# A change to a kernel

A Trainium2 kernel in Tile. Each change is traced through the code before it is run; then its result is given, and at the end why.

## The inputs

From the reference program:

~~~python
kernel_name = 'mk_adaln_d1_jaxref_r8_f4a0f6'
~~~

The reference program's inputs, by name, type and shape:

~~~text
L0_attn_x: float32 [2, 1024, 256]
L0_attn_Wq: float32 [256, 2048]
L0_attn_bq: float32 [2048]
L0_attn_Wk: float32 [256, 2048]
L0_attn_bk: float32 [2048]
L0_attn_Wv: float32 [256, 2048]
L0_attn_bv: float32 [2048]
L0_attn_Wo: float32 [2048, 256]
L0_attn_bo: float32 [256]
L0_ffn_wq_gate: int32 [704, 256]
L0_ffn_s_gate: float32 [704]
L0_ffn_wq_up: int32 [704, 256]
L0_ffn_s_up: float32 [704]
L0_ffn_wq_down: int32 [256, 704]
L0_ffn_s_down: float32 [256]
L0_c: float32 [2, 256]
L0_wmod: float32 [256, 1536]
~~~

## The kernel

This version passes the check below.

~~~python
from contextlib import ExitStack
import numpy as np
import concourse.bass as bass
import concourse.tile as tile
from concourse import mybir
from concourse.bass import ts
from concourse.masks import make_identity
from concourse._compat import with_exitstack
F32 = mybir.dt.float32
I32 = mybir.dt.int32
AF = mybir.ActivationFunctionType
ALU = mybir.AluOpType
PSUM = bass.MemoryType.PSUM
P = 128
B, S, D = 2, 1024, 256
H, DH = 16, 128
HID = 704
NT = S // P
KC = D // P
HG = 2
NG = H // HG
NF = (HID + P - 1) // P
QB = 512
NB = S // QB
EPS = 1e-5
ZERO_POINT = 128.0
SCALE = DH ** -0.5
MASKED = -1e37
FLT_MAX = float(np.finfo(np.float32).max)
@with_exitstack
def adaln_block(ctx: ExitStack, tc: tile.TileContext, a, cos_d, sin_d, out):
    nc = tc.nc
    pool = lambda name, bufs, **k: ctx.enter_context(tc.tile_pool(name=name, bufs=bufs, **k))
    const = pool("const", 1)
    small = pool("small", 6)
    xnp = pool("xn", 4)
    fpool = pool("f", 2)
    ps_a = pool("ps_a", 2, space=PSUM)
    ps_o = pool("ps_o", 1, space=PSUM)
    ps_y = pool("ps_y", 1, space=PSUM)
    ps_sc = pool("ps_sc", 2, space=PSUM)
    x = [const.tile([P, NT, D], F32, name=f"x{b}") for b in range(B)]
    x_d = a["L0_attn_x"]
    rows = xnp.tile([P, D], F32, tag="xn", name="rows")[:48, :P]
    rows_s = const.tile([2 + 2 * NF, P], F32, name="rows_s")
    row_c = xnp.tile([P, D], F32, tag="xn", name="row_c")[: B * KC, :P]
    R_BQ, R_BK, R_BV = 0, 16, 32
    R_SD, R_SG, R_SU = 0, 2, 2 + NF
    full = (HID // P) * P
    wmod = fpool.tile([P, KC, 6 * D], F32, tag="f", name="wmod")
    def load_wmod(eng, c0, c1):
        for k in range(KC):
            eng.dma_start(wmod[:, k, c0:c1], a["L0_wmod"][k * P : (k + 1) * P, c0:c1])
    nc.scalar.dma_start(row_c, a["L0_c"].rearrange("b (k p) -> (b k) p", p=P))
    load_wmod(nc.scalar, 0, 2 * D)
    for t in range(NT):
        nc.sync.dma_start(x[0][:, t, :], x_d[0, ts(t, P), :])
    ident = const.tile([P, P], F32, name="ident")
    make_identity(nc, ident)
    ones = const.tile([P, P], F32, name="ones")
    nc.gpsimd.memset(ones, 1.0)
    warm = const.tile([P, 1], F32, name="warm")
    nc.scalar.activation(warm, ones[:, :1], AF.Silu)
    for r, name in ((R_BQ, "L0_attn_bq"), (R_BK, "L0_attn_bk"), (R_BV, "L0_attn_bv")):
        nc.scalar.dma_start(rows[r : r + H, :], a[name].rearrange("(h p) -> h p", p=P))
    eps_t = const.tile([P, 1], F32, name="eps_t")
    nc.gpsimd.memset(eps_t, EPS)
    mask = const.tile([P, NT, P], F32, name="mask")
    nc.gpsimd.memset(mask, 0.0)
    nc.gpsimd.affine_select(
        out=mask[:, NT - 1, :],
        in_=mask[:, NT - 1, :],
        compare_op=ALU.is_ge,
        fill=MASKED,
        base=0,
        pattern=[[-1, P]],
        channel_multiplier=1,
    )
    nc.gpsimd.memset(rows_s, 0.0)
    cols = const.tile([P, 48], F32, name="cols")
    cols_s = const.tile([P, 2 + 2 * NF], F32, name="cols_s")
    modT = const.tile([P, 4, KC, B], F32, name="modT")
    gate = {
        (n, b): const.tile([P, D], F32, name=f"g{n}{b}") for n in ("a", "b") for b in range(B)
    }
    bo_bc = const.tile([P, D], F32, name="bo_bc")
    bvacc = const.tile([P, D], F32, name="bvacc")
    sc = const.tile([P, B, KC], F32, name="sc")
    def modulation(which):
        pm = ps_a.tile([P, 512], F32, tag="a", name=f"pm{which}")
        for n in range(2):
            m = 3 * (which // 2) + n
            for f in range(KC):
                at = (n * KC + f) * B
                for k in range(KC):
                    nc.tensor.matmul(
                        pm[:, at : at + B],
                        wmod[:, k, m * D + f * P : m * D + (f + 1) * P],
                        sc[:, :, k],
                        start=(k == 0),
                        stop=(k == KC - 1),
                    )
        nc.vector.tensor_copy(
            modT[:, which : which + 2].rearrange("p n f b -> p (n f b)"), pm[:, : 2 * KC * B]
        )
        nc.vector.tensor_scalar(modT[:, which + 1], modT[:, which + 1], 1.0, None, ALU.add)
    sc_bcs = []
    def gates(n, b):
        if not sc_bcs:
            t = fpool.tile([P, B, KC, P], F32, tag="f", name="sc_bc")
            for b_ in range(B):
                for k in range(KC):
                    nc.gpsimd.tensor_scalar(t[:, b_, k, :], ones, sc[:, b_, k : k + 1], None, ALU.mult)
            sc_bcs.append(t)
        m = {"a": 2, "b": 5}[n]
        pg = ps_a.tile([P, 512], F32, tag="a", name=f"pg_{n}{b}")
        for k in range(KC):
            nc.tensor.matmul(
                pg[:, :D],
                sc_bcs[0][:, b, k, :],
                wmod[:, k, m * D : (m + 1) * D],
                start=(k == 0),
                stop=(k == KC - 1),
            )
        sgn = xnp.tile([P, D], F32, tag="xn", name=f"sgn_{n}{b}")
        nc.vector.tensor_scalar(sgn, pg[:, :D], 0.0, 2.0, ALU.is_ge, ALU.mult)
        mag = xnp.tile([P, D], F32, tag="xn", name=f"mag_{n}{b}")
        nc.vector.tensor_scalar(mag, pg[:, :D], -1.0, None, ALU.mult)
        nc.vector.scalar_tensor_tensor(mag, pg[:, :D], 0.25, mag, ALU.max, ALU.max)
        nc.vector.scalar_tensor_tensor(gate[n, b], sgn, -1.0, mag, ALU.add, ALU.mult)
    def turn_rows(src, name):
        n = src.shape[0]
        pt = ps_a.tile([P, 512], F32, tag="a", name=f"pt_{name}")
        nc.tensor.transpose(pt[:, :n], src, ident[:n, :n])
        return pt[:, :n]
    hpool = pool("hT", 1)
    wpool = pool("w", 2)
    vpool = pool("v", 2)
    qkpool = pool("qk", 2)
    rot = pool("rot", 2)
    ppool = pool("p", 3)
    ptpool = pool("pT", 1)
    opool = pool("attnT", 2)
    cos_t = hpool.tile([P, S], F32, tag="cs0", name="cos_t")
    sin_t = hpool.tile([P, S], F32, tag="cs1", name="sin_t")
    stats = {}
    def ln_stats(b, name, t):
        if t == 0:
            stats[b, name] = (
                small.tile([P, NT, 2], F32, tag="mv", name=f"mv_{name}{b}", bufs=2),
                small.tile([P, NT], F32, tag="rstd", name=f"rstd_{name}{b}", bufs=2),
            )
        st = small.tile([P, 6], F32, tag="st", name=f"st_{name}{b}_{t}")
        nc.vector.bn_stats(st, x[b][:, t, :])
        nc.vector.bn_aggr(stats[b, name][0][:, t, :], st)
    def ln_rstd(b, name, t0, t1):
        mv, rstd = stats[b, name]
        nc.scalar.activation(rstd[:, t0:t1], mv[:, t0:t1, 1], AF.Sqrt, bias=eps_t)
        nc.vector.reciprocal(rstd[:, t0:t1], rstd[:, t0:t1])
    xns = {}
    def ln_scale(b, name, blk):
        mv, rstd = stats[b, name]
        for t in range(4 * blk, 4 * blk + 4):
            xn = xnp.tile([P, D], F32, tag="xn", name=f"xn_{name}{b}_{t}")
            nc.vector.tensor_scalar(
                xn, x[b][:, t, :], mv[:, t, 0:1], rstd[:, t : t + 1], ALU.subtract, ALU.mult
            )
            xns[b, name, t] = xn
    def ln_turn(b, name, blk, which, dest):
        for f in range(KC):
            pt = ps_a.tile([P, 512], F32, tag="a", name=f"ptx_{name}{b}_{blk}_{f}")
            for j in range(4):
                nc.tensor.transpose(
                    pt[:, ts(j, P)], xns[b, name, 4 * blk + j][:, ts(f, P)], ident
                )
            nc.vector.tensor_scalar(
                dest[:, f, :],
                pt,
                modT[:, which + 1, f, b : b + 1],
                modT[:, which, f, b : b + 1],
                ALU.mult,
                ALU.add,
            )
    wT = {n: const.tile([P, KC, HID], F32, name=f"w{n}T") for n in ("gate", "up")}
    wdT = [const.tile([P, NF, D], F32, name=f"wdT{b}") for b in range(B)]
    deqs = {}
    def ffn_weight_load(n, r_s):
        raw = fpool.tile([P, NF, D], I32, tag="f", name=f"raw_{n}")
        src = a[f"L0_ffn_wq_{n}"]
        nc.scalar.dma_start(raw[:, : NF - 1, :], src[:full].rearrange("(c p) d -> p c d", p=P))
        nc.scalar.dma_start(raw[: HID - full, NF - 1, :], src[full:])
        deq = fpool.tile([P, NF, D], F32, tag="f", name=f"deq_{n}")
        for c in range(NF):
            m = min(P, HID - c * P)
            nc.gpsimd.tensor_scalar(
                deq[:m, c, :],
                raw[:m, c, :],
                -ZERO_POINT,
                cols_s[:m, r_s + c : r_s + c + 1],
                ALU.add,
                ALU.mult,
            )
        deqs[n] = deq
    def ffn_weight_turn(n, k):
        for c0, c1 in ((0, 4), (4, NF)):
            pt = ps_a.tile([P, 512], F32, tag="a", name=f"ptw_{n}{k}{c0}")
            for c in range(c0, c1):
                m = min(P, HID - c * P)
                nc.tensor.transpose(
                    pt[:, (c - c0) * P : (c - c0) * P + m], deqs[n][:m, c, ts(k, P)], ident[:m, :m]
                )
            w = min(c1 * P, HID) - c0 * P
            nc.scalar.copy(wT[n][:, k, c0 * P : c0 * P + w], pt[:, :w])
    def ffn_down_load():
        raw = fpool.tile([P, KC, HID], I32, tag="f", name="raw_down")
        nc.scalar.dma_start(raw, a["L0_ffn_wq_down"].rearrange("(k p) h -> p k h", p=P))
        deq = fpool.tile([P, KC, NF * P], F32, tag="f", name="deq_down")
        nc.gpsimd.memset(deq[:, :, HID:], 0.0)
        for k in range(KC):
            nc.gpsimd.tensor_scalar(
                deq[:, k, :HID],
                raw[:, k, :],
                -ZERO_POINT,
                cols_s[:, R_SD + k : R_SD + k + 1],
                ALU.add,
                ALU.mult,
            )
        deqs["down"] = deq
    def ffn_down_turn(c0):
        pt = ps_a.tile([P, 512], F32, tag="a", name=f"ptw_down{c0}")
        for c in range(c0, c0 + 2):
            for k in range(KC):
                nc.tensor.transpose(
                    pt[:, (c - c0) * D + k * P : (c - c0) * D + (k + 1) * P],
                    deqs["down"][:, k, ts(c, P)],
                    ident,
                )
        for b in range(B):
            nc.vector.tensor_tensor(
                wdT[b][:, c0 : c0 + 2, :],
                pt.rearrange("p (c d) -> p c d", c=2),
                gate["b", b].unsqueeze(1).to_broadcast([P, 2, D]),
                ALU.mult,
            )
    hT = {}
    def load_proj(b, g):
        w = {}
        for n in ("q", "k", "v"):
            t = wpool.tile([P, KC, HG * DH], F32, tag=f"w{n}", name=f"w{n}_{b}{g}")
            nc.sync.dma_start(
                t, a[f"L0_attn_W{n}"][:, ts(g, HG * DH)].rearrange("(k p) n -> p k n", p=P)
            )
            w[n] = t
        weights[b, g] = w
    def load_out(b, g):
        t = wpool.tile([P, HG, D], F32, tag="wo", name=f"wo_{b}{g}")
        nc.sync.dma_start(
            t, a["L0_attn_Wo"][ts(g, HG * DH), :].rearrange("(h p) d -> p h d", p=P)
        )
        if b == 0:
            for h in range(HG):
                c = R_BV + g * HG + h
                bw = small.tile([P, D], F32, tag="bw", name=f"bw_{g}{h}", bufs=2)
                nc.gpsimd.tensor_scalar(bw, t[:, h, :], cols[:, c : c + 1], None, ALU.mult)
                nc.gpsimd.tensor_tensor(bvacc, bvacc, bw, ALU.add)
        for h in range(HG):
            nc.gpsimd.tensor_tensor(t[:, h, :], t[:, h, :], gate["a", b], ALU.mult)
        weights[b, g]["o"] = t
    gbo = {}
    def bias_row():
        pb = ps_y.tile([P, 512], F32, tag="y", name="pbias")
        nc.tensor.matmul(pb[:, :D], ones, bvacc, start=True, stop=True)
        nc.vector.tensor_tensor(bo_bc, pb[:, :D], bo_bc, ALU.add)
        for b in range(B):
            gbo[b] = const.tile([P, D], F32, name=f"gbo{b}")
            nc.gpsimd.tensor_tensor(gbo[b], gate["a", b], bo_bc, ALU.mult)
    def add_bias(b, t):
        nc.gpsimd.tensor_tensor(x[b][:, t, :], x[b][:, t, :], gbo[b], ALU.add)
    vs, qks, outs, dens, rdens, probs, pTs = {}, {}, {}, {}, {}, {}, {}
    weights = {}
    def project_v(b, g, t):
        if t == 0:
            vs[b, g] = vpool.tile([P, NT, HG * DH], F32, tag="v", name=f"v_{b}{g}")
        pv = ps_a.tile([P, 512], F32, tag="a", name=f"pv_{b}{g}{t}")
        for j in range(2):
            n, r = divmod(t + j, QB // P)
            for k in range(KC):
                nc.tensor.matmul(
                    pv[:, ts(j, HG * DH)],
                    hT[b, n][:, k, ts(r, P)],
                    weights[b, g]["v"][:, k, :],
                    start=(k == 0),
                    stop=(k == KC - 1),
                )
        nc.scalar.copy(vs[b, g][:, t : t + 2, :].rearrange("p t d -> p (t d)"), pv)
    def project_qk(u, s, n):
        b, g, h = u
        head = g * HG + h
        if n == 0:
            qks[u, s] = qkpool.tile([P, S], F32, tag=f"{s}T", name=f"{s}T_{b}{g}{h}")
        dst = qks[u, s]
        pq = ps_a.tile([P, 512], F32, tag="a", name=f"p{s}_{b}{g}{h}{n}")
        for k in range(KC):
            nc.tensor.matmul(
                pq,
                weights[b, g][s][:, k, ts(h, DH)],
                hT[b, n][:, k, :],
                start=(k == 0),
                stop=(k == KC - 1),
            )
        c = (R_BQ if s == "q" else R_BK) + head
        sl, half = ts(n, QB), DH // 2
        r1 = rot.tile([P, QB], F32, tag="r1", name=f"r1_{s}{b}{g}{h}{n}")
        for to, of in ((slice(0, half), slice(half, DH)), (slice(half, DH), slice(0, half))):
            nc.scalar.activation(r1[to], pq[of], AF.Identity, bias=cols[of, c : c + 1])
        nc.vector.scalar_tensor_tensor(
            dst[:, sl], pq, cols[:, c : c + 1], cos_t[:, sl], ALU.add, ALU.mult
        )
        nc.gpsimd.tensor_tensor(r1, r1, sin_t[:, sl], ALU.mult)
        nc.gpsimd.tensor_tensor(dst[:, sl], dst[:, sl], r1, ALU.add)
    def score(u, i):
        b, g, h = u
        tag = f"{b}{g}{h}{i}"
        qT, kT = qks[u, "q"], qks[u, "k"]
        L = (i + 1) * P
        if i == 0:
            dens[u] = small.tile([P, NT], F32, tag="den", name=f"den_{tag}", bufs=3)
            rdens[u] = small.tile([P, NT], F32, tag="rden", name=f"rden_{tag}", bufs=3)
        ps = ps_sc.tile([P, S], F32, tag="sc", name=f"ps_{tag}")
        for c in range(0, L, 512):
            e = min(L, c + 512)
            nc.tensor.matmul(ps[:, c:e], qT[:, ts(i, P)], kT[:, c:e], start=True, stop=True)
        nmax = small.tile([P, 1], F32, tag="nmax", name=f"nmax_{tag}")
        nc.vector.tensor_tensor_reduce(
            ps[:, :L],
            ps[:, :L],
            mask[:, NT - 1 - i :, :].rearrange("p t k -> p (t k)"),
            -SCALE,
            FLT_MAX,
            ALU.add,
            ALU.min,
            nmax,
        )
        return ps, nmax
    def expo(u, i, ps, nmax):
        b, g, h = u
        tag = f"{b}{g}{h}{i}"
        L = (i + 1) * P
        p = ppool.tile([P, S], F32, tag="p", name=f"p_{tag}")
        nc.scalar.activation(
            p[:, :L], ps[:, :L], AF.Exp, bias=nmax, scale=-1.0, accum_out=dens[u][:, i : i + 1]
        )
        probs[u, i] = p
    t32 = [const.tile([P, 4, 4, 4 * (j + 1), 32], F32, name=f"t32_{j}") for j in range(NB)]
    def turned(u, i):
        b, g, h = u
        blk, j = divmod(i, 4)
        p = probs.pop((u, i))
        nc.vector.transpose(
            t32[blk][:, :, j, : i + 1, :].rearrange("p c k b -> p k c b"),
            p[:, : (i + 1) * P].rearrange("p (k c a) -> p k c a", c=4, a=32),
        )
        if j < 3:
            return
        pT = ptpool.tile(
            [P, 4, 4, 4 * (blk + 1), 32], F32, tag=f"pT{blk}", name=f"pT_{b}{g}{h}{blk}"
        )
        pTs[u, blk] = pT
        for c in range(4):
            for r in range(4):
                nc.sync.dma_start(pT[ts(c, 32), r], t32[blk][ts(r, 32), c])
    pos = {}
    def values(u, blk, k0, k1):
        b, g, h = u
        if blk == 0 and k0 == 0:
            outs[u] = opool.tile([P, S], F32, tag="o", name=f"o_{b}{g}{h}")
        if k0 == 0:
            pos[u, blk] = ps_o.tile([P, 512], F32, tag="o", name=f"po_{b}{g}{h}{blk}")
        po = pos[u, blk]
        last = 4 * blk + 3
        pT = pTs[u, blk].rearrange("p r i k b -> p i r k b")
        for k in range(k0, k1):
            off = max(0, k - 4 * blk)
            nc.tensor.matmul(
                po[:, off * P :],
                vs[b, g][:, k, ts(h, DH)],
                pT[:, off:, :, k, :],
                start=(k == 0),
                stop=(k == last),
            )
        if k1 == last + 1:
            nc.scalar.copy(outs[u][:, ts(blk, QB)], po)
    def project_out(u, t):
        b, g, h = u
        if t % 4 == 0:
            nc.vector.reciprocal(rdens[u][:, t : t + 4], dens[u][:, t : t + 4])
        py = ps_y.tile([P, 512], F32, tag="y", name=f"py_{b}{g}{h}{t}")
        nc.tensor.matmul(
            py[:, :D], outs[u][:, ts(t, P)], weights[b, g]["o"][:, h, :], start=True, stop=True
        )
        nc.vector.scalar_tensor_tensor(
            x[b][:, t, :], py[:, :D], rdens[u][:, t : t + 1], x[b][:, t, :], ALU.mult, ALU.add
        )
    h2s, gTs = {}, {}
    def new_h2(b, blk):
        tag = (f"hT{blk}", f"cs{blk}")[b]
        h2s[b, blk] = hpool.tile([P, KC, QB], F32, tag=tag, name=f"h2_{b}{blk}")
        return h2s[b, blk]
    def hidden(b, blk, c):
        if c == 0:
            gTs[b, blk] = fpool.tile([P, NF, QB], F32, tag="f", name=f"gT_{b}{blk}")
        m = min(P, HID - c * P)
        pg = ps_sc.tile([P, S], F32, tag="sc", name=f"pgu_{b}{blk}{c}")
        for j, n in enumerate(("gate", "up")):
            for k in range(KC):
                nc.tensor.matmul(
                    pg[:m, ts(j, QB)],
                    wT[n][:, k, c * P : c * P + m],
                    h2s[b, blk][:, k, :],
                    start=(k == 0),
                    stop=(k == KC - 1),
                )
        sg = ppool.tile([P, QB], F32, tag="p", name=f"sg_{b}{blk}{c}")
        nc.scalar.activation(sg[:m], pg[:m, :QB], AF.Silu)
        nc.vector.tensor_tensor(gTs[b, blk][:m, c, :], sg[:m], pg[:m, QB:], ALU.mult)
    def down(b, blk, j):
        t = blk * 4 + j
        pd = ps_y.tile([P, 512], F32, tag="y", name=f"pd_{b}{t}")
        for c in range(NF):
            m = min(P, HID - c * P)
            nc.tensor.matmul(
                pd[:, :D],
                gTs[b, blk][:m, c, ts(j, P)],
                wdT[b][:m, c, :],
                start=(c == 0),
                stop=(c == NF - 1),
            )
        yo = rot.tile([P, D], F32, tag="r1", name=f"yo_{b}{t}")
        nc.vector.tensor_tensor(yo, pd[:, :D], x[b][:, t, :], ALU.add)
        nc.sync.dma_start(out[b, ts(t, P), :], yo)
    units = [(b, g, h) for b in range(B) for g in range(NG) for h in range(HG)]
    N = len(units)
    def extras(n, i):
        if n == 0 and i in (4, 6):
            gates("a", i // 2 - 2)
            if i == 4:
                load_out(0, 0)
        if n == 1 and i in (1, 4):
            gates("b", i // 4)
        if n == 1 and i == 7:
            modulation(2)
        if n == 2 and i == 1:
            nc.vector.tensor_copy(cols_s, turn_rows(rows_s, "rows_s"))
        if n == 2 and i == 4:
            nc.gpsimd.dma_start(
                x[1], x_d[1].rearrange("(t p) d -> p t d", p=P)
            )
        if n == 3 and i == 2:
            ffn_weight_load("gate", R_SG)
        if n == 4 and i in (1, 5):
            ffn_weight_turn("gate", i // 4)
        if n == 5 and i == 2:
            ffn_weight_load("up", R_SU)
        if n == 6 and i in (1, 5):
            ffn_weight_turn("up", i // 4)
        if n == 7 and i == 2:
            ffn_down_load()
        if n == 8 and i in (1, 3, 5):
            ffn_down_turn(i - 1)
        if n == 13:
            ln_stats(1, "a", i)
        if n == 14 and i == 1:
            ln_rstd(1, "a", 0, NT)
        if n == 14 and i in (3, 6):
            ln_scale(1, "a", i // 3 - 1)
        if n == 14 and i in (5, 7):
            blk = i // 2 - 2
            hT[1, blk] = hpool.tile([P, KC, QB], F32, tag=f"hT{blk}", name=f"hT1_{blk}")
            ln_turn(1, "a", blk, 0, hT[1, blk])
        if n == 14 and i == 2:
            bias_row()
        if n == 15:
            add_bias(0, i)
        if n == 20:
            add_bias(1, i)
        if n == 28:
            ln_stats(0, "b", i)
        if n == 29 and i == 1:
            ln_rstd(0, "b", 0, NT)
        if n == 30 and i in (4, 6):
            ln_scale(0, "b", i // 2 - 2)
        if n == 30 and i in (5, 7):
            blk = i // 2 - 2
            ln_turn(0, "b", blk, 2, new_h2(0, blk))
    with tc.manual_schedule():
        load_proj(0, 0)
        for t_d, t in ((cos_d, cos_t), (sin_d, sin_t)):
            nc.scalar.dma_start(t[:, :QB], t_d[:, :QB])
        pc = turn_rows(row_c, "row_c")
        nc.scalar.activation(sc.rearrange("p b k -> p (b k)"), pc, AF.Silu)
        modulation(0)
        nc.vector.tensor_copy(cols, turn_rows(rows, "rows"))
        for blk in range(NB):
            hT[0, blk] = hpool.tile([P, KC, QB], F32, tag=f"hT{blk}", name=f"hT0_{blk}")
            for t in range(4 * blk, 4 * blk + 4):
                ln_stats(0, "a", t)
            ln_rstd(0, "a", 4 * blk, 4 * blk + 4)
            ln_scale(0, "a", blk)
            ln_turn(0, "a", blk, 0, hT[0, blk])
            for s in ("q", "k"):
                project_qk(units[0], s, blk)
            if blk == 0:
                for t_d, t in ((cos_d, cos_t), (sin_d, sin_t)):
                    nc.sync.dma_start(t[:, QB:], t_d[:, QB:])
                load_wmod(nc.sync, 2 * D, 6 * D)
        for t in (0, 2):
            project_v(0, 0, t)
        nc.gpsimd.memset(bvacc, 0.0)
        for t in t32:
            nc.gpsimd.memset(t, 0.0)
        nc.gpsimd.dma_start(rows_s[R_SD : R_SD + 2, :], a["L0_ffn_s_down"].rearrange("(k p) -> k p", p=P))
        for r, name in ((R_SG, "L0_ffn_s_gate"), (R_SU, "L0_ffn_s_up")):
            nc.gpsimd.dma_start(rows_s[r : r + NF - 1, :], a[name][:full].rearrange("(k p) -> k p", p=P))
            nc.gpsimd.dma_start(
                rows_s[r + NF - 1 : r + NF, : HID - full],
                a[name][full:].rearrange("(k p) -> k p", k=1),
            )
        nc.gpsimd.dma_start(
            bo_bc, a["L0_attn_bo"].rearrange("(o d) -> o d", o=1).to_broadcast([P, D])
        )
        for n, u in enumerate(units):
            b, g, h = u
            prev = units[n - 1] if n else None
            nxt = units[n + 1] if n + 1 < N else None
            nb, ng = (b, g + 1) if g + 1 < NG else (b + 1, 0)
            more = nb < B
            for i in range(NT):
                ps, nmax = score(u, i)
                if i >= 1:
                    turned(u, i - 1)
                elif prev:
                    turned(prev, NT - 1)
                expo(u, i, ps, nmax)
                if i < 4 and n > 1:
                    project_out(units[n - 2], 4 + i)
                if i >= 4 and prev:
                    project_out(prev, i - 4)
                if i in (1, 3, 4, 6) and nxt:
                    project_qk(nxt, *{1: ("q", 0), 3: ("k", 0), 4: ("q", 1), 6: ("k", 1)}[i])
                if i in (5, 6) and prev:
                    values(prev, 1, 4 * (i - 5), 4 * (i - 4))
                if i == 7:
                    values(u, 0, 0, 4)
                if i in (0, 2):
                    if h == 0:
                        project_v(b, g, 4 + i)
                    elif more:
                        project_v(nb, ng, i)
                extras(n, i)
                if i == 3 and h == 0 and more:
                    load_proj(nb, ng)
                if i == 5 and h == 1 and more:
                    load_out(nb, ng)
        u, prev = units[-1], units[-2]
        turned(u, 7)
        for c in range(4):
            hidden(0, 0, c)
            project_out(prev, 4 + c)
            project_out(u, c)
        values(u, 1, 0, 8)
        hidden(0, 0, 4)
        for t in range(4, NT):
            project_out(u, t)
            if t == 5:
                hidden(0, 0, 5)
        hidden(0, 1, 0)
        for t in range(NT):
            ln_stats(1, "b", t)
        ln_rstd(1, "b", 0, NT)
        ln_scale(1, "b", 0)
        for c in range(1, NF):
            hidden(0, 1, c)
            if c < 5:
                down(0, 0, c - 1)
        ln_turn(1, "b", 0, 2, new_h2(1, 0))
        ln_scale(1, "b", 1)
        for c in range(NF):
            hidden(1, 0, c)
            if c in (1, 2, 3, 4):
                down(0, 1, c - 1)
        ln_turn(1, "b", 1, 2, new_h2(1, 1))
        for c in range(NF):
            hidden(1, 1, c)
            if c in (1, 2, 3, 4):
                down(1, 0, c - 1)
        for j in range(4):
            down(1, 1, j)
_INS = [
    "L0_attn_x", "L0_attn_Wq", "L0_attn_bq", "L0_attn_Wk", "L0_attn_bk", "L0_attn_Wv",
    "L0_attn_bv", "L0_attn_Wo", "L0_attn_bo", "L0_ffn_wq_gate", "L0_ffn_s_gate",
    "L0_ffn_wq_up", "L0_ffn_s_up", "L0_ffn_wq_down", "L0_ffn_s_down", "L0_c", "L0_wmod",
]
def _rotary_tables():
    f = np.float32
    inv = f(1.0) / f(10000.0) ** (np.arange(0, DH, 2, dtype=f) / f(DH))
    pos = np.outer(np.arange(S, dtype=f), inv).T
    cos, sin = np.cos(pos), np.sin(pos)
    return (
        np.ascontiguousarray(np.concatenate([cos, cos]).astype(f)),
        np.ascontiguousarray(np.concatenate([-sin, sin]).astype(f)),
    )
def kernel(**inputs):
    import concourse.bacc as bacc
    from concourse.bass_utils import run_bass_kernel_spmd
    nc = bacc.Bacc(
        "TRN2", target_bir_lowering=False, num_devices=1, dynamic_dma_scratch_size=4096
    )
    arrays, args = {}, {}
    def given(name, v):
        v = np.ascontiguousarray(v)
        arrays[name] = v
        return nc.dram_tensor(name, v.shape, mybir.dt.from_np(v.dtype), kind="ExternalInput").ap()
    for name in _INS:
        args[name] = given(f"in_{name}", inputs[name])
    cos, sin = _rotary_tables()
    cos_d, sin_d = given("rotary_cos", cos), given("rotary_sin", sin)
    out = nc.dram_tensor("out_0", (B, S, D), F32, kind="ExternalOutput").ap()
    with tile.TileContext(nc) as tc:
        adaln_block(tc, args, cos_d, sin_d, out)
    r = run_bass_kernel_spmd(nc, [arrays], core_ids=[0])
    return r.results[0]["out_0"]
~~~

## The check

Each version is built for the chip and then run in the instruction-level simulator with its race detector on. The run must end, and the outputs must be finite and agree with the reference within bounds. A version can fail by a data race, a semaphore race, a deadlock, NaN or inf, wrong values, a read of memory that it has not written, or a refusal by the build. The simulator fills memory that was never written with NaN and refuses most reads of bytes that still belong to an earlier tile. Tile gives a tile its slot at its first write; tiles of one tag take their slots in the order in which the code first writes them, while other ready work may be reordered; a deadlock over slots is found when the kernel is built.

## Change 1, to the kernel above

~~~diff
--- before.py
+++ after.py
@@ -100,8 +100,12 @@
                         start=(k == 0),
                         stop=(k == KC - 1),
                     )
+        pms[which] = pm
+    pms = {}
+    def shift_scale(which):
         nc.vector.tensor_copy(
-            modT[:, which : which + 2].rearrange("p n f b -> p (n f b)"), pm[:, : 2 * KC * B]
+            modT[:, which : which + 2].rearrange("p n f b -> p (n f b)"),
+            pms[which][:, : 2 * KC * B],
         )
         nc.vector.tensor_scalar(modT[:, which + 1], modT[:, which + 1], 1.0, None, ALU.add)
     sc_bcs = []
@@ -153,13 +157,14 @@
         st = small.tile([P, 6], F32, tag="st", name=f"st_{name}{b}_{t}")
         nc.vector.bn_stats(st, x[b][:, t, :])
         nc.vector.bn_aggr(stats[b, name][0][:, t, :], st)
-    def ln_rstd(b, name, t0, t1):
+    def ln_sqrt(b, name, t0, t1):
         mv, rstd = stats[b, name]
         nc.scalar.activation(rstd[:, t0:t1], mv[:, t0:t1, 1], AF.Sqrt, bias=eps_t)
-        nc.vector.reciprocal(rstd[:, t0:t1], rstd[:, t0:t1])
     xns = {}
     def ln_scale(b, name, blk):
         mv, rstd = stats[b, name]
+        sl = ts(blk, 4)
+        nc.vector.reciprocal(rstd[:, sl], rstd[:, sl])
         for t in range(4 * blk, 4 * blk + 4):
             xn = xnp.tile([P, D], F32, tag="xn", name=f"xn_{name}{b}_{t}")
             nc.vector.tensor_scalar(
@@ -449,6 +454,7 @@
             gates("b", i // 4)
         if n == 1 and i == 7:
             modulation(2)
+            shift_scale(2)
         if n == 2 and i == 1:
             nc.vector.tensor_copy(cols_s, turn_rows(rows_s, "rows_s"))
         if n == 2 and i == 4:
@@ -470,7 +476,7 @@
         if n == 13:
             ln_stats(1, "a", i)
         if n == 14 and i == 1:
-            ln_rstd(1, "a", 0, NT)
+            ln_sqrt(1, "a", 0, NT)
         if n == 14 and i in (3, 6):
             ln_scale(1, "a", i // 3 - 1)
         if n == 14 and i in (5, 7):
@@ -486,7 +492,7 @@
         if n == 28:
             ln_stats(0, "b", i)
         if n == 29 and i == 1:
-            ln_rstd(0, "b", 0, NT)
+            ln_sqrt(0, "b", 0, NT)
         if n == 30 and i in (4, 6):
             ln_scale(0, "b", i // 2 - 2)
         if n == 30 and i in (5, 7):
@@ -498,21 +504,31 @@
             nc.scalar.dma_start(t[:, :QB], t_d[:, :QB])
         pc = turn_rows(row_c, "row_c")
         nc.scalar.activation(sc.rearrange("p b k -> p (b k)"), pc, AF.Silu)
+        for t in range(4):
+            ln_stats(0, "a", t)
+        ln_sqrt(0, "a", 0, 4)
         modulation(0)
-        nc.vector.tensor_copy(cols, turn_rows(rows, "rows"))
+        pr = turn_rows(rows, "rows")
+        for t in range(4, 6):
+            ln_stats(0, "a", t)
+        ln_scale(0, "a", 0)
         for blk in range(NB):
             hT[0, blk] = hpool.tile([P, KC, QB], F32, tag=f"hT{blk}", name=f"hT0_{blk}")
-            for t in range(4 * blk, 4 * blk + 4):
-                ln_stats(0, "a", t)
-            ln_rstd(0, "a", 4 * blk, 4 * blk + 4)
-            ln_scale(0, "a", blk)
-            ln_turn(0, "a", blk, 0, hT[0, blk])
-            for s in ("q", "k"):
-                project_qk(units[0], s, blk)
-            if blk == 0:
-                for t_d, t in ((cos_d, cos_t), (sin_d, sin_t)):
-                    nc.sync.dma_start(t[:, QB:], t_d[:, QB:])
-                load_wmod(nc.sync, 2 * D, 6 * D)
+        shift_scale(0)
+        nc.vector.tensor_copy(cols, pr)
+        ln_turn(0, "a", 0, 0, hT[0, 0])
+        for s in ("q", "k"):
+            project_qk(units[0], s, 0)
+        for t in range(6, NT):
+            ln_stats(0, "a", t)
+        ln_sqrt(0, "a", 4, NT)
+        ln_scale(0, "a", 1)
+        ln_turn(0, "a", 1, 0, hT[0, 1])
+        for t_d, t in ((cos_d, cos_t), (sin_d, sin_t)):
+            nc.sync.dma_start(t[:, QB:], t_d[:, QB:])
+        load_wmod(nc.sync, 2 * D, 6 * D)
+        for s in ("q", "k"):
+            project_qk(units[0], s, 1)
         for t in (0, 2):
             project_v(0, 0, t)
         nc.gpsimd.memset(bvacc, 0.0)
@@ -576,7 +592,7 @@
         hidden(0, 1, 0)
         for t in range(NT):
             ln_stats(1, "b", t)
-        ln_rstd(1, "b", 0, NT)
+        ln_sqrt(1, "b", 0, NT)
         ln_scale(1, "b", 0)
         for c in range(1, NF):
             hidden(0, 1, c)
~~~

### Trace

1. The hunks, in the order of the diff.
- `modulation`: the two VectorE instructions leave it. It now ends in `pms[which] = pm`; a new `shift_scale(which)` reads `pms[which]` (PSUM tag "a", two slots) and writes `modT`.
- `ln_rstd` becomes `ln_sqrt`: only the Sqrt on `rstd[:, t0:t1]` stays.
- `ln_scale`: gains an in-place reciprocal on `rstd[:, ts(blk, 4)]`.
- `extras`, n == 1: `shift_scale(2)` follows `modulation(2)`.
- `extras`, n == 14 and n == 29: renamed calls.
- Prologue: statistics, Sqrt, rows transpose and scaling move ahead of `shift_scale(0)` and the `cols` copy. The `blk` loop is unrolled; both hT tiles are named first; the sync loads of the second table halves and of `wmod` move after the second `ln_turn`.
- Tail: renamed call for (1, "b").

2. Names. `pms[which] = pm` stands at body depth inside `modulation`, after its loops, and `pms = {}` follows in the enclosing function. Both closures are called only later, within `tc.manual_schedule()`, so the dict exists. `modulation(0)` precedes `shift_scale(0)` and `modulation(2)` directly precedes `shift_scale(2)`. The old name `ln_rstd` was called at four places: the prologue loop, n == 14, n == 29 and the tail. All four are replaced.

3. PSUM tag "a", two slots. First writes in code order are pt_row_c, pm0, pt_rows, ptx 0_0, ptx 0_1, then the projections.
- pt_row_c takes slot 0, and its only reader is the Silu into `sc`.
- pm0 takes slot 1 and stays live until `shift_scale(0)`.
- pt_rows needs a slot while pm0 is still unread. Does that starve it? The Silu that frees slot 0 is written earlier, and it waits on the `row_c` transpose and that load. `modulation(0)` on TensorE also needs `sc` from it, so slot 0 comes free before pt_rows is reached.
- ptx 0_0 needs slot 1, freed by the copy in `shift_scale(0)`; ptx 0_1 needs slot 0, freed by `nc.vector.tensor_copy(cols, pr)`.
Between pt_rows and these, nothing else takes tag "a": `ln_stats` and `ln_scale` use no PSUM. At most two tiles are live at once.

4. Can the engine queues close a cycle there? VectorE now runs: stats 0..3, stats 4..5, reciprocal 0:4, four scalings, `shift_scale(0)`, `cols`, two `ln_turn` evacuations. ScalarE runs Silu, then Sqrt on 0:4. TensorE runs the row_c transpose, modulation, the rows transpose, then the ptx transposes.
The first VectorE wait is on the x loads; the reciprocal waits on the Sqrt, which waits on `bn_aggr` 0..3, already earlier on VectorE, and on the Silu. The Silu waits on TensorE's first transpose, which waits on no VectorE instruction in the list. TensorE's first wait on VectorE is for the scaled tiles and the two freed slots, all of which precede the evacuations. Every edge points backwards in the written order.

5. SBUF tag "xn", four slots. `row_c` is written first and then `rows`, leaving two. `ln_scale(0, "a", 0)` writes four tiles. Is `rows` still held by a later reader when the fourth tile wants its slot? `pr = turn_rows(rows, "rows")` now stands before `ln_scale(0, "a", 0)`; the `cols` copy that remains later reads PSUM `pr`, not `rows`. The row_c transpose is earlier still. So the two slots are freed by TensorE work that does not depend on the scalings. Had the rows transpose stayed after the scalings this would have been the deadlock, but the printed order avoids it.
For `ln_scale(0, "a", 1)` the four slots belong to the block 0 tiles; their last readers are the eight transposes of `ln_turn(0, "a", 0, ...)`, written before. Those transposes wait on slots freed by earlier VectorE instructions, so VectorE stalling here does not hold them up.

6. Statistics. `ln_stats(0, "a", 0)` creates mv and rstd once, at t == 0. The trips cover t = 0..3, 4..5, and 6..7: eight in all, none repeated. `ln_sqrt(0, "a", 0, 4)` reads mv 0..3, written. `ln_sqrt(0, "a", 4, NT)` reads mv 4..7, after t = 6, 7.
The "st" tag has six slots, each read by the very next `bn_aggr` on VectorE.

7. Reciprocal counts. `sl` is 0:4 for blk 0 and 4:8 for blk 1, an SBUF fp32 slice, the same operand kind as before. Could a half be inverted twice or not at all?
- (0, a): Sqrt 0:4, reciprocal 0:4, then Sqrt 4:8, reciprocal 4:8.
- (1, a): Sqrt 0:8 at n = 14 i = 1; `i // 3 - 1` gives blk 0 at i = 3 and blk 1 at i = 6.
- (0, b): Sqrt 0:8 at n = 29; `i // 2 - 2` gives 0 at i = 4 and 1 at i = 6, in n = 30.
- (1, b): Sqrt in the tail, `ln_scale` 0 and then 1, with the second before its `ln_turn`.
Each half is inverted exactly once, before the scalings that read it in the same call. The same-engine read of rstd just after its write needs a semaphore by the Trainium skill's VectorE page; these are Tile-tracked tiles, so Tile supplies that wait.

8. First reads of `modT` and `cols`. `ln_turn(0, "a", 0, ...)` reads modT rows 0 and 1, and `shift_scale(0)` is written before it. `project_qk` reads `cols` as bias; the copy precedes it. For which = 2, `shift_scale(2)` runs at n = 1, far ahead of the n = 30 read. The pm2 tile is read before the next tag "a" tiles need its slot, since the copy is issued immediately.

9. Moved loads. `cos_t[:, QB:]` and `sin_t[:, QB:]` are now written after the second `ln_turn`, but before `project_qk(units[0], s, 1)`, the first reader of columns 512..1023. Block 0 reads only 0..511, loaded on the scalar queue before the transpose of `row_c`. `wmod` columns 512..1535 are first read by `gates("a", 0)` at n = 0 i = 4, after their load; `modulation(0)` reads only columns 0..511. Key tiles for both blocks exist before `project_v`, which reads blk 0 for t = 0..3.

10. PSUM sharing. pm0 and pt_rows sit in different two-slot tiles, each its own bank. TensorE writes pt_rows while VectorE touches only SBUF, and the later PSUM reads are ordered by tile dependencies. The groups in pm0 run one after another, as written in the unchanged loop, so no `first_mm` clears a group still open.

11. No fault was found. The riskiest place is the four-slot "xn" tag with the rows transpose against the early scalings, together with pm0 held across pt_rows; `pr = turn_rows(rows, "rows")` before `ln_scale(0, "a", 0)` closes it. The arithmetic is unchanged, only regrouped. The forecast is that the version passes.

Verdict before the run: it passes the check (chance of passing: 94 in 100).

### Result

The version passed the check. It also gave the right result on a Trainium2 chip.

## Why change 1 passed

A near version deadlocked:

~~~text
DeadlockException: Deadlock detected!
Tile xn_a0_3_208 (needed by I-209, InstTensorScalarPtr from kernel.py::170) is waiting for a slot of tag 'xn' of pool 'xn' (bufs=4); all of that tag's slots are held by rows_81, xn_a0_0_202, xn_a0_1_204, xn_a0_2_206.
If the tiles on a line above must be live at the same time, raise bufs= for their tag or give some of them another tag.
  line 643, in kernel: with tile.TileContext(nc) as tc:
~~~

From that version to this one:

~~~diff
--- before.py
+++ after.py
@@ -509,4 +509,5 @@
         ln_sqrt(0, "a", 0, 4)
         modulation(0)
+        pr = turn_rows(rows, "rows")
         for t in range(4, 6):
             ln_stats(0, "a", t)
@@ -515,6 +516,6 @@
             hT[0, blk] = hpool.tile([P, KC, QB], F32, tag=f"hT{blk}", name=f"hT0_{blk}")
         shift_scale(0)
+        nc.vector.tensor_copy(cols, pr)
         ln_turn(0, "a", 0, 0, hT[0, 0])
-        nc.vector.tensor_copy(cols, turn_rows(rows, "rows"))
         for s in ("q", "k"):
             project_qk(units[0], s, 0)
~~~

The tight place is tag "xn" of a pool with four slots. `row_c` and `rows` are both xn tiles, and `ln_scale(0, "a", 0)` now writes four more before `shift_scale(0)`. All four stay live until the transposes in `ln_turn(0, "a", 0, 0, hT[0, 0])`, so `rows` has to be released without help from that `ln_turn`. The line `pr = turn_rows(rows, "rows")`, placed before the scaling, does this: the last reader of `rows` is then a TensorE transpose written earlier, and the later `nc.vector.tensor_copy(cols, pr)` reads PSUM only.

The near version has the transpose of `rows` after `ln_turn`. Its message lists the holders as `rows_81`, `xn_a0_0_202`, `xn_a0_1_204` and `xn_a0_2_206`, with `xn_a0_3_208` waiting. `row_c` is absent, so its slot had been freed. The fourth scaled tile needs the slot of `rows`, whose reader is written behind `ln_turn`, and `ln_turn` transposes that fourth tile. The rule comes from the message: a tile waits while all of its tag's slots are held.

The early `pr` also takes a PSUM slot of tag "a" beside pm0. Two slots suffice, since `pc` is consumed by the Silu and both copies, which free the slots of pm0 and `pr`, precede the `ptx` tiles.

The trace in hindsight. The forecast was right. Step 5 decided it: it counted `row_c`, `rows` and four scaled tiles against four slots, and said that a rows transpose left after the scalings would deadlock; the near version's message shows it for a transpose that stands behind `ln_turn` as well. Step 5 left that condition out and is too broad: a rows transpose between the scalings and `ln_turn` would wait on no scaled tile, so TensorE could still run it and release `rows`. Step 3 covers the other side, the two PSUM slots held by pm0 and pt_rows.

One loose detail, in step 9: "Block 0 reads only 0..511, loaded on the scalar queue before the transpose of `row_c`" is right for the tables, but "Key tiles for both blocks exist before `project_v`, which reads blk 0 for t = 0..3" names the wrong tiles: `project_v` reads `hT[b, n]` and the "v" weights, not keys. The hT tiles for block 0 are written before it, so the conclusion stands. The pass settles the slot and ordering questions.

To carry over. When tiles of one tag are written earlier than before, count every tile of that tag still awaiting a reader, and check that the last reader of each older one is written before the tile that needs its slot, or at least does not wait on that tile or on work held up behind it, whether directly, behind other work on its engine or through another engine. If that reader is moved ahead into PSUM, count the PSUM tag's slots as well.
